# A change to a kernel

A Trainium2 kernel in Tile for eight cores. Each change is traced through the code before it is run; then its result is given, and at the end why.

## The inputs

From the reference program:

~~~python
kernel_name = 'mk_flamingo_gated_d1_seqx_r4_356c52'
~~~

The reference program's inputs, by name, type and shape, before any split over the cores:

~~~text
x: bfloat16 [32, 128, 512]
ctx_2048: bfloat16 [32, 128, 512]
g_xattn: bfloat16 [1]
g_ffn: bfloat16 [1]
L0_xattn_q_w: bfloat16 [512, 512]
L0_xattn_q_b: bfloat16 [512]
L0_xattn_k_w: bfloat16 [512, 512]
L0_xattn_k_b: bfloat16 [512]
L0_xattn_v_w: bfloat16 [512, 512]
L0_xattn_v_b: bfloat16 [512]
L0_xattn_k_img_w: bfloat16 [512, 512]
L0_xattn_k_img_b: bfloat16 [512]
L0_xattn_v_img_w: bfloat16 [512, 512]
L0_xattn_v_img_b: bfloat16 [512]
L0_xattn_o_w: bfloat16 [512, 512]
L0_xattn_o_b: bfloat16 [512]
L0_xattn_norm_q_w: bfloat16 [512]
L0_xattn_norm_k_w: bfloat16 [512]
L0_xattn_norm_k_img_w: bfloat16 [512]
L0_ffn_W_fc: bfloat16 [2048, 512]
L0_ffn_W_proj: bfloat16 [512, 2048]
~~~

## The kernel

This version passes the check below.

~~~python
from contextlib import ExitStack
import numpy as np
import concourse.tile as tile
from concourse import mybir
from concourse.libnrt import PhysicalAddress, get_dma_mask_from_physical, logical_to_physical_core_id
from concourse.masks import make_identity
F32 = mybir.dt.float32
BF16 = mybir.dt.bfloat16
U16 = mybir.dt.uint16
ALU = mybir.AluOpType
ACTF = mybir.ActivationFunctionType
AX = mybir.AxisListType
ALL = ("core_a", "core_b", "hbm")
P = 128
NB = 4
D = 512
HID = 2048
ET_ = mybir.EngineType
EPS32 = float(np.finfo(np.float32).eps)
SCALE = 1.0 / float(np.sqrt(32.0))
def input_shard_spec():
    return {
        "x": (ALL, None, None),
        "ctx_2048": (ALL, None, None),
        "L0_ffn_W_fc": (ALL, None),
        "L0_ffn_W_proj": (None, ALL),
    }
ORDER = """
ab1:D as1 sg1:D km1:x xst0 km0:s xst1 sgs1 tg1 xrs0:A xn0 xtp0 xrs1:G tg ksq1 xT0:D ksq0 xn1:D wqk qm0:s xtp1
mask1 kr0:A kn0 kr1:A kn1 xT1:D vm0:s ktp1 vc0 qsq0 ktp0 qr0:A qn0:A qtp0 kT1:A xst2 kT0:A qm1:x qT0:A xst3
qsq1 obt S0 qr1:A val1:G xrs2:A res1 M00 vm2:x ab2:D M01 M02 qn1:A M03 km3:x vc2 mtp0 neg0:D qtp1 xrs3:G ST0
ksq3 as2 qT1:A kr3:A E02 tpw1 km2:x xn2:G E03 E00 E01 xtp2 mine1:A res0 kn3 S1 ksq2 L0 rLa0 mask2 xT2:D M12
M11 rLb0 U0 send1 qm2:x M10 M13 vm1:s kr2:A aT0 mtp1 sg2:D xn3:G vc1 op0 neg1:D kn2 qsq2 ST1 xtp3 qr2:A x10
xT3:D qn2:A ktp2 qtp2 kT2:D qT2:D res2 E11 E10 E12 ktp3 qm3:x sgs2 E13 st0 S2 kT3:A M22 qsq3 val2:G rs0:G M23
M21 L1 qr3:A M20 rLa1 qn3:A U1 tpw2 rLb1 vm3:s qtp3 vc3 mtp2 yn0:G neg2:D qT3:A ytp0 aT1 ST2 yT0:D mine2:A E22
op1 E20 F01:s x11 E23 E21 R01 send2 F02:x res3 st1 S3 M33 M31 rs1:A L2 U2 M32 M30 F00:x R02 F03:s rLa2 rLb2
yn1:G aT2 H02 H01 R03 mtp3 ytp1 op2 yT1:A neg3:D x12 ST3 E30 G02:G E31 E33 E32 F10:x H03 F12:s R00 st2 R12 H00
R10 G03:G G00:D G01:D F11:x F13:s rs2:A R13 L3 R11 fs0:x H10 H12 rLa3 fb0 yn2:D rLb3 U3 G12:G H13 aT3 y00:s
sp0 ytp2 op3 H11 yT2:A ra0 x13 F21:x st3 R21 F20:s y01:x rs3:G H21 G13:G yn3 G21:D r20 G11:D ytp3 o00 G10:G
yT3:D R20 o01 F23:s R23 F33:x fs1:x e01 R33 F32:s F31:s fb1 R32 R31 sp1 H33 F30:x G33:D F22:s H23 H32 H31
y11:x ra1 G23:G r21 y10:x H20 G31:D G20:D R30 R22 H22 G32:G H30 G22:G G30:G fs3:x fs2:x y20:s o11 fb2 sp2 o10
fb3 sp3 ra2 r22 e11 o20 y21:x y30:s o21 e20 e21 ra3 r23 o30 y31:x e30 o31 e31
"""
def kernel(tc, ins, outs):
    nc = tc.nc
    out = outs[0]
    x, ctx = ins["x"], ins["ctx_2048"]
    with (
        tc.sbuf_pool(name="const", bufs=1) as cp,
        tc.sbuf_pool(name="work", bufs=2) as wp,
        tc.psum_pool(name="ps", bufs=1) as pp,
        tc.manual_schedule(engines={ET_.PE, ET_.DVE, ET_.Activation, ET_.Pool}),
    ):
        def psum(tag, shape, name, dt=F32):
            return pp.tile(shape, dt, name=name, tag=tag or "x", bufs=4)
        ctx2 = ctx.rearrange("b t d -> (b t) d")
        xv = x.rearrange("b t d -> t b d")
        ctxT = [cp.tile([P, 4, 256], BF16, name=f"ctxT{h}") for h in range(2)]
        wT = {nm: cp.tile([P, 4, 512], BF16, name="wT_" + nm) for nm in "kqvo"}
        x_sb = [cp.tile([P, 2, D], BF16, name=f"x_sb{h}") for h in range(2)]
        wf = cp.tile([P, 2, 8, 64], BF16, name="wf")
        wpj = cp.tile([P, 4, 4, 64], BF16, name="wpj")
        bias = {nm: cp.tile([P, D], BF16, name="bias_" + nm) for nm in "vo"}
        b_row = {nm: cp.tile([P, D], BF16, name="b_row_" + nm) for nm in "kq"}
        for nm in "kq":
            nc.vector.memset(b_row[nm][:], 0.0)
        nw = {nm: cp.tile([P, D], BF16, name="norm_" + nm) for nm in "kq"}
        full = {"k": "k_img", "q": "q", "v": "v_img", "o": "o"}
        def load_weight(k):
            nc.sync.dma_start_transpose(out=wT[k][:], in_=ins[f"L0_xattn_{full[k]}_w"][:, :])
        def load_row(dst, src):
            nc.sync.dma_start(out=dst[:], in_=src[None, :].to_broadcast((P, D)))
        def load_bias(k):
            load_row(bias[k], ins[f"L0_xattn_{full[k]}_b"])
        def load_ctx(h):
            nc.sync.dma_start_transpose(out=ctxT[h][:], in_=ctx2[256 * h : 256 * h + 256, :])
        def load_x(h):
            nc.sync.dma_start(out=x_sb[h][:], in_=xv[:, 2 * h : 2 * h + 2, :])
        load_ctx(0)
        nc.sync.dma_start(out=wf[:], in_=ins["L0_ffn_W_fc"].rearrange("(j p) (g e) -> p j g e", p=P, e=64))
        load_weight("k")
        nc.sync.dma_start(out=b_row["k"][0:1, :], in_=ins["L0_xattn_k_img_b"][None, :])
        load_x(0)
        load_weight("q")
        nc.sync.dma_start(out=b_row["q"][0:1, :], in_=ins["L0_xattn_q_b"][None, :])
        load_row(nw["k"], ins["L0_xattn_norm_k_img_w"])
        load_row(nw["q"], ins["L0_xattn_norm_q_w"])
        load_weight("v")
        load_bias("v")
        load_ctx(1)
        load_x(1)
        load_weight("o")
        load_bias("o")
        nc.sync.dma_start(out=wpj[:], in_=ins["L0_ffn_W_proj"].rearrange("(c p) (g e) -> p c g e", p=P, e=64))
        nc.scalar.preload_act_table_set("natural_log_exp_and_others")
        ident = cp.tile([P, P], BF16, name="ident")
        make_identity(nc, ident[:])
        g_sb = cp.tile([P, 2], BF16, name="g_sb")
        nc.gpsimd.dma_start(out=g_sb[:, 0:1], in_=ins["g_xattn"][None, :].to_broadcast((P, 1)))
        nc.gpsimd.dma_start(out=g_sb[:, 1:2], in_=ins["g_ffn"][None, :].to_broadcast((P, 1)))
        ones = cp.tile([P, P], BF16, name="ones")
        nc.vector.memset(ones[:], 1.0)
        inv32 = cp.tile([P, 1], F32, name="inv32")
        nc.vector.memset(inv32[:], 1.0 / 32.0)
        mhalf = cp.tile([P, 1], F32, name="mhalf")
        nc.vector.memset(mhalf[:], -0.5)
        eps_t = {v: cp.tile([P, 1], F32, name=f"eps{k}") for k, v in enumerate((1e-5, 1e-6, EPS32))}
        for v, t in eps_t.items():
            nc.vector.memset(t[:], v)
        Ms = []
        for b in range(NB):
            m = cp.tile([P, 4, P], BF16, name=f"M{b}")
            nc.vector.memset(m[:], 0.0)
            Ms.append(m)
        wps = psum("s", [P, 4, P], "warm")
        for k in range(9):
            nc.tensor.matmul(wps[:], lhsT=Ms[0][:, 0, :], rhs=Ms[0][:], start=True, stop=True)
        wqk_bc = cp.tile([P, D], BF16, name="wqk_bc")
        tg = cp.tile([P, 2], F32, name="tg")
        obias = cp.tile([P, D], F32, name="obias")
        x1 = [cp.tile([P, D], F32, name=f"x1_{b}") for b in range(NB)]
        xnT = [cp.tile([P, 4, P], BF16, name=f"xnT{b}") for b in range(NB)]
        kT = [cp.tile([P, 4, P], BF16, name=f"kT{b}") for b in range(NB)]
        qT = [cp.tile([P, 4, P], BF16, name=f"qT{b}") for b in range(NB)]
        V = [cp.tile([P, D], BF16, name=f"V{b}") for b in range(NB)]
        xn2T = [cp.tile([P, 4, P], BF16, name=f"xn2T{b}") for b in range(NB)]
        o_sb = [cp.tile([P, D], BF16, name=f"o_sb{b}") for b in range(NB)]
        mine1 = cp.tile([P, 2, 4, P], BF16, name="mine1")
        mine2 = cp.tile([P, 2, 4, P], BF16, name="mine2")
        every1 = cp.tile([P, 8, 1024], BF16, name="every1")
        every2 = cp.tile([P, 8, 1024], BF16, name="every2")
        W1 = every1[:].rearrange("p r (j c h) -> p r j c h", j=2, c=4)
        W2 = every2[:].rearrange("p r (j d) -> p r j d", j=2)
        def rstd_of(e, dst, src, eps, scale=1.0):
            if e == "G":
                nc.gpsimd.tensor_scalar(out=dst, in0=src, scalar1=scale, scalar2=eps, op0=ALU.mult, op1=ALU.add)
                nc.gpsimd.tensor_tensor(out=dst, in0=dst, in1=mhalf[:], op=ALU.pow)
            else:
                nc.scalar.activation(out=dst, in_=src, func=ACTF.Ln, bias=eps_t[eps][:], scale=scale)
                nc.scalar.activation(out=dst, in_=dst, func=ACTF.Exp, scale=-0.5)
        def small(name, w=1):
            return wp.tile([P, w], F32, name=name, tag=name, bufs=4)
        def copy(e, dst, src):
            if e == "A":
                nc.scalar.activation(out=dst, in_=src, func=ACTF.Copy)
            else:
                nc.vector.tensor_copy(out=dst, in_=src)
        ENG = {None: nc.vector, "D": nc.vector, "G": nc.gpsimd}
        xs = [x_sb[b // 2][:, b % 2, :] for b in range(NB)]
        steps = ORDER.split()
        T = {}
        ops = {}
        def op(f):
            ops[f.__name__] = f
            return f
        def transposed(src, t, name):
            tp = psum(t, [P, 4, P], name, BF16)
            for dk in range(4):
                nc.tensor.transpose(tp[:, dk, :], src[:, dk * P : (dk + 1) * P], ident[:])
            return tp
        def layernorm_stats(src, k):
            st = small("st", 6)
            nc.vector.bn_stats(out=st[:], in_=src)
            T[k] = small("mv", 2)
            nc.vector.bn_aggr(out=T[k][:], in_=st[:])
        def layernorm_rstd(e, k, kr):
            T[kr] = small("rs")
            rstd_of(e, T[kr][:], T[k][:, 1:2], 1e-5)
        def layernorm_apply(e, src, k, kr, kn):
            T[kn] = wp.tile([P, D], BF16, name="xn", tag="xn", bufs=3)
            ENG[e].tensor_scalar(out=T[kn][:], in0=src, scalar1=T[k][:, 0:1], scalar2=T[kr][:], op0=ALU.subtract, op1=ALU.mult)
        @op
        def wqk(b, q, e, t):
            nc.gpsimd.tensor_tensor(out=wqk_bc[:], in0=nw["k"][:], in1=nw["q"][:], op=ALU.mult)
        @op
        def tga(b, q, e, t):
            nc.scalar.activation(out=tg[:], in_=g_sb[:], func=ACTF.Exp, scale=2.0)
        @op
        def tgd(b, q, e, t):
            nc.vector.tensor_scalar(out=tg[:], in0=tg[:], scalar1=1.0, scalar2=None, op0=ALU.add)
            nc.vector.reciprocal(out=tg[:], in_=tg[:])
            nc.vector.tensor_scalar(out=tg[:], in0=tg[:], scalar1=-2.0, scalar2=1.0, op0=ALU.mult, op1=ALU.add)
        @op
        def obt(b, q, e, t):
            nc.vector.tensor_scalar(out=obias[:], in0=bias["o"][:], scalar1=tg[:, 0:1], scalar2=None, op0=ALU.mult)
        @op
        def res(b, q, e, t):
            nc.gpsimd.tensor_tensor(out=x1[b][:], in0=xs[b], in1=obias[:], op=ALU.add)
        wsh = {1: wf, 2: wpj}
        mine = {1: mine1, 2: mine2}
        def bc(t):
            return t[:].unsqueeze(2).to_broadcast((P, 16, 64))
        def w3(k):
            return wsh[k][:].rearrange("p a g e -> p (a g) e")
        def w_part(e, k, nm, func, keep, put):
            T[nm, k] = wp.tile([P, 16, 64], BF16, name=nm, tag=nm, bufs=2)
            if e == "D":
                src, dst = w3(k).bitcast(U16), T[nm, k][:].bitcast(U16)
                nc.vector.tensor_scalar(out=dst, in0=src, scalar1=keep, scalar2=put, op0=ALU.bitwise_and, op1=ALU.bitwise_or)
            else:
                nc.scalar.activation(out=T[nm, k][:], in_=w3(k), func=func)
        @op
        def ab(k, q, e, t):
            w_part(e, k, "ab", ACTF.Abs, 0x7FFF, 0)
        @op
        def sg(k, q, e, t):
            w_part(e, k, "sg", ACTF.Sign, 0x8000, 0x3F80)
        @op
        def wscale(k, q, e, t):
            asum = small("asum", 16)
            nc.vector.tensor_reduce(out=asum[:], in_=w3(k), axis=AX.X, op=ALU.add, apply_absolute_value=True)
            T["sc", k] = wp.tile([P, 16], BF16, name="sc", tag="sc", bufs=2)
            nc.vector.tensor_scalar(out=T["sc", k][:], in0=asum[:], scalar1=1.0 / 64.0, scalar2=1e-8, op0=ALU.mult, op1=ALU.max)
            T["th", k] = small("th", 16)
            nc.vector.tensor_scalar(out=T["th", k][:], in0=T["sc", k][:], scalar1=0.501953125, scalar2=None, op0=ALU.mult)
        @op
        def mask(k, q, e, t):
            ENG[e].tensor_tensor(out=T["ab", k][:], in0=T["ab", k][:], in1=bc(T["th", k]), op=ALU.is_gt)
        @op
        def sgs(k, q, e, t):
            nc.gpsimd.tensor_tensor(out=T["sg", k][:], in0=T["sg", k][:], in1=bc(T["sc", k]), op=ALU.mult)
        @op
        def val(k, q, e, t):
            ENG[e].tensor_tensor(out=T["ab", k][:], in0=T["ab", k][:], in1=T["sg", k][:], op=ALU.mult)
        @op
        def tpw(k, q, e, t):
            qv = T["ab", k][:].rearrange("p (j g) e -> p j (g e)", j=4 if k == 2 else 2)
            T["tpw", k] = psum(t, [P, 2, 4, P], "tpw", BF16)
            for j in range(2):
                for c in range(4):
                    src = qv[:, c, j * P : (j + 1) * P] if k == 2 else qv[:, j, c * P : (c + 1) * P]
                    nc.tensor.transpose(T["tpw", k][:, j, c, :], src, ident[:])
        @op
        def minew(k, q, e, t):
            copy(e, mine[k][:], T["tpw", k][:])
        @op
        def send(k, q, e, t):
            every = every1 if k == 1 else every2
            if k == 1:
                shared = [every1, every2, *rcv.values()]
                T["cc"] = outer.enter_context(tc.collective(replica_groups=[list(range(8))], shared_outs=[t[:] for t in shared], sems=2 + len(pieces)))
                T["sem"] = dict(zip(pieces, T["cc"].sems[2:]))
            cc = T["cc"]
            cc.remote_dma_broadcast_einops(every[:], mine[k][:].rearrange("p j c h -> p (j c h)"), remote_sem=cc.sems[k - 1], repeat="R p f -> S p R f")
            cc.wait_inc(cc.sems[k - 1], 16, acquire=[every[:]])
        @op
        def xst(b, q, e, t):
            layernorm_stats(xs[b], ("xmv", b))
        @op
        def xrs(b, q, e, t):
            layernorm_rstd(e, ("xmv", b), ("xrs", b))
        @op
        def xn(b, q, e, t):
            layernorm_apply(e, xs[b], ("xmv", b), ("xrs", b), ("xn", b))
        @op
        def xtp(b, q, e, t):
            T["xtp", b] = transposed(T["xn", b], t, "xtp")
        @op
        def xT(b, q, e, t):
            copy(e, xnT[b][:], T["xtp", b][:])
        def proj(k, src, b, t):
            T[k + "m", b] = ps = psum(t, [P, 512], k + "m")
            on_pe = f"{k}c{b}" not in steps
            if on_pe:
                nc.tensor.matmul(ps[:], lhsT=ones[:], rhs=b_row[k][:], start=True, stop=False)
            for dk in range(4):
                nc.tensor.matmul(ps[:], lhsT=src[:, dk, :], rhs=wT[k][:, dk, :], start=dk == 0 and not on_pe, stop=dk == 3)
            T[k, b] = ps
        def ctx_of(b):
            return ctxT[b // 2][:, :, (b % 2) * P : (b % 2 + 1) * P]
        @op
        def km(b, q, e, t):
            proj("k", ctx_of(b), b, t)
        @op
        def qm(b, q, e, t):
            proj("q", xnT[b], b, t)
        def add_bias(k, b):
            T[k, b] = wp.tile([P, D], BF16, name=k + "c", tag="kqc", bufs=4)
            nc.vector.tensor_tensor(out=T[k, b][:], in0=T[k + "m", b][:], in1=bias[k][:], op=ALU.add)
        @op
        def kc(b, q, e, t):
            add_bias("k", b)
        @op
        def qc(b, q, e, t):
            add_bias("q", b)
        def sumsq(k, b):
            sq = wp.tile([P, D], BF16, name="sq", tag="sq", bufs=2)
            T["ss" + k, b] = small("ssq")
            nc.scalar.activation(out=sq[:], in_=T[k, b][:], func=ACTF.Square, accum_out=T["ss" + k, b][:])
        @op
        def ksq(b, q, e, t):
            sumsq("k", b)
        @op
        def qsq(b, q, e, t):
            sumsq("q", b)
        @op
        def kr(b, q, e, t):
            rstd_of(e, T["ssk", b][:], T["ssk", b][:], 1e-6, 1.0 / D)
        @op
        def qr(b, q, e, t):
            rstd_of(e, T["ssq", b][:], T["ssq", b][:], 1e-6, 1.0 / D)
        @op
        def kw(b, q, e, t):
            T["kw", b] = wp.tile([P, D], BF16, name="kw", tag="kw", bufs=2)
            nc.gpsimd.tensor_tensor(out=T["kw", b][:], in0=T["k", b][:], in1=wqk_bc[:], op=ALU.mult)
        def normed(e, k, b, src):
            dst = T[k + "n", b] = wp.tile([P, D], BF16, name="kqn", tag="kqn", bufs=4)
            if e == "A":
                nc.scalar.activation(out=dst[:], in_=src[:], func=ACTF.Copy, scale=T["ss" + k, b][:])
            else:
                nc.vector.tensor_scalar(out=dst[:], in0=src[:], scalar1=T["ss" + k, b][:], scalar2=None, op0=ALU.mult)
        @op
        def kn(b, q, e, t):
            if ("kw", b) in T:
                normed(e, "k", b, T["kw", b])
            else:
                T["kn", b] = wp.tile([P, D], BF16, name="kqn", tag="kqn", bufs=4)
                nc.vector.scalar_tensor_tensor(out=T["kn", b][:], in0=T["k", b][:], scalar=T["ssk", b][:], in1=wqk_bc[:], op0=ALU.mult, op1=ALU.mult)
        @op
        def qn(b, q, e, t):
            normed(e, "q", b, T["q", b])
        @op
        def ktp(b, q, e, t):
            T["ktp", b] = transposed(T["kn", b], t, "ktp")
        @op
        def qtp(b, q, e, t):
            T["qtp", b] = transposed(T["qn", b], t, "qtp")
        @op
        def kTo(b, q, e, t):
            copy(e, kT[b][:], T["ktp", b][:])
        @op
        def qTo(b, q, e, t):
            copy(e, qT[b][:], T["qtp", b][:])
        @op
        def vm(b, q, e, t):
            T["vm", b] = psum(t, [P, 512], "vm")
            for dk in range(4):
                nc.tensor.matmul(T["vm", b][:], lhsT=ctx_of(b)[:, dk, :], rhs=wT["v"][:, dk, :], start=dk == 0, stop=dk == 3)
        @op
        def vc(b, q, e, t):
            nc.vector.tensor_tensor(out=V[b][:], in0=T["vm", b][:], in1=bias["v"][:], op=ALU.add)
        @op
        def S(b, q, e, t):
            T["S", b] = [psum("s", [P, 4, P], "S") for _ in range(4)]
            for ob in range(4):
                for i in range(4):
                    r = slice(32 * i, 32 * i + 32)
                    nc.tensor.matmul(T["S", b][i][:, ob, :], lhsT=qT[b][r, ob, :], rhs=kT[b][r, ob, :], start=True, stop=True, tile_position=(32 * i, 0))
        @op
        def M(b, i, e, t):
            nc.vector.tensor_reduce(out=Ms[b][:, :, 32 * i : 32 * i + 1], in_=T["S", b][i][:], axis=AX.X, op=ALU.max, negate=True)
        @op
        def mtp(b, q, e, t):
            T["mtp", b] = psum(t, [P, 4, P], "mtp", BF16)
            for ob in range(4):
                nc.tensor.transpose(T["mtp", b][:, ob, :], Ms[b][:, ob, :], ident[:])
        @op
        def neg(b, q, e, t):
            T["neg", b] = wp.tile([P, 4, P], BF16, name="negm", tag="negm", bufs=2)
            copy(e, T["neg", b][:], T["mtp", b][:])
        @op
        def ST(b, q, e, t):
            T["E", b] = wp.tile([P, 4, 4, P], BF16, name="E", tag="E", bufs=2)
            T["ST", b] = sts = [psum("s", [P, 4, P], "ST") for _ in range(4)]
            for i in range(4):
                nc.tensor.matmul(sts[i][:], lhsT=ones[32 * i : 32 * i + 1, :], rhs=T["neg", b][32 * i : 32 * i + 1, :, :], start=True, stop=False, tile_position=(32 * i, 0), skip_group_check=True)
            for ob in range(4):
                for i in range(4):
                    r = slice(32 * i, 32 * i + 32)
                    nc.tensor.matmul(sts[i][:, ob, :], lhsT=kT[b][r, ob, :], rhs=qT[b][r, ob, :], start=False, stop=True, tile_position=(32 * i, 0), skip_group_check=True)
        @op
        def E(b, i, e, t):
            nc.scalar.activation(out=T["E", b][:, i], in_=T["ST", b][i][:], func=ACTF.Exp, scale=SCALE)
        @op
        def L(b, q, e, t):
            T["L", b] = psum(t, [P, 4, P], "L")
            for i in range(4):
                nc.tensor.matmul(T["L", b][32 * i : 32 * i + 32, :, :], lhsT=ones[:, 0:32], rhs=T["E", b][:, i], start=True, stop=True, tile_position=(0, 32 * i))
        @op
        def U(b, q, e, t):
            T["U", b] = psum(t, [P, 4, P], "U")
            for ob in range(4):
                for i in range(4):
                    hd = ob * 4 + i
                    nc.tensor.matmul(T["U", b][32 * i : 32 * i + 32, ob, :], lhsT=V[b][:, 32 * hd : 32 * hd + 32], rhs=T["E", b][:, i, ob, :], start=True, stop=True, tile_position=(0, 32 * i))
        @op
        def rLa(b, q, e, t):
            T["rL", b] = wp.tile([P, 4, P], F32, name="rL", tag="rL", bufs=2)
            nc.scalar.activation(out=T["rL", b][:], in_=T["L", b][:], func=ACTF.Ln)
        @op
        def rLb(b, q, e, t):
            nc.scalar.activation(out=T["rL", b][:], in_=T["rL", b][:], func=ACTF.Exp, scale=-1.0)
        @op
        def aT(b, q, e, t):
            T["aT", b] = wp.tile([P, 4, P], BF16, name="aT", tag="aT", bufs=2)
            nc.vector.tensor_tensor(out=T["aT", b][:], in0=T["U", b][:], in1=T["rL", b][:], op=ALU.mult)
        @op
        def opj(b, q, e, t):
            T["op", b] = psum(t, [P, 512], "op")
            for ob in range(4):
                nc.tensor.matmul(T["op", b][:], lhsT=T["aT", b][:, ob, :], rhs=wT["o"][:, ob, :], start=ob == 0, stop=ob == 3)
        @op
        def x1o(b, q, e, t):
            nc.vector.scalar_tensor_tensor(out=x1[b][:], in0=T["op", b][:], scalar=tg[:, 0:1], in1=x1[b][:], op0=ALU.mult, op1=ALU.add)
        @op
        def st(b, q, e, t):
            layernorm_stats(x1[b][:], ("mv", b))
        @op
        def rs(b, q, e, t):
            layernorm_rstd(e, ("mv", b), ("rs", b))
        @op
        def yn(b, q, e, t):
            layernorm_apply(e, x1[b][:], ("mv", b), ("rs", b), ("yn", b))
        @op
        def ytp(b, q, e, t):
            T["ytp", b] = transposed(T["yn", b], t, "ytp")
        @op
        def yT(b, q, e, t):
            copy(e, xn2T[b][:], T["ytp", b][:])
        @op
        def F(b, q, e, t):
            if ("h", b) not in T:
                T["h", b] = wp.tile([P, 16, P], BF16, name="h", tag="h", bufs=4)
                T["h2", b] = wp.tile([P, 16, P], BF16, name="h2", tag="h2", bufs=3)
            T["F", b, q] = psum(t, [P, 4, P], "F")
            for k in range(4):
                kk = 4 * q + k
                for dk in range(4):
                    nc.tensor.matmul(T["F", b, q][:, k, :], lhsT=W1[:, kk // 2, kk % 2, dk, :], rhs=xn2T[b][:, dk, :], start=dk == 0, stop=dk == 3)
        @op
        def R(b, q, e, t):
            T["R", b, q] = wp.tile([P, 4, P], BF16, name="hr", tag="hr", bufs=3)
            nc.scalar.activation(out=T["R", b, q][:], in_=T["F", b, q][:], func=ACTF.Relu)
        @op
        def H(b, q, e, t):
            nc.vector.tensor_tensor(out=T["h", b][:, 4 * q : 4 * q + 4, :], in0=T["R", b, q][:], in1=T["R", b, q][:], op=ALU.mult)
        @op
        def G(b, q, e, t):
            h = T["h", b][:, 4 * q : 4 * q + 4, :]
            ENG[e].tensor_tensor(out=T["h2", b][:, 4 * q : 4 * q + 4, :], in0=h, in1=h, op=ALU.mult)
        @op
        def fs(b, q, e, t):
            T["fs", b] = psum(t, [P, P], "fs")
            for k in range(16):
                g = k % 4
                nc.tensor.matmul(T["fs", b][32 * g : 32 * g + 32, :], lhsT=ones[:, 0:32], rhs=T["h2", b][:, k, :], start=k < 4, stop=k >= 12, tile_position=(0, 32 * g))
        @op
        def fb(b, q, e, t):
            T["fb", b] = wp.tile([P, P], F32, name="fb", tag="fb", bufs=2)
            nc.vector.tensor_copy(out=T["fb", b][:], in_=T["fs", b][:])
        @op
        def sp(b, q, e, t):
            T["sp", b] = psum(t, [P, 1], "sp")
            nc.tensor.matmul(T["sp", b][:], lhsT=T["fb", b][:], rhs=inv32[:], start=True, stop=True)
        @op
        def ra(b, q, e, t):
            T["r2", b] = small("r2")
            rstd_of("A", T["r2", b][:], T["sp", b][:], EPS32, 1.0 / HID)
        @op
        def r2(b, q, e, t):
            nc.vector.tensor_tensor(out=T["r2", b][:], in0=T["r2", b][:], in1=tg[:, 1:2], op=ALU.mult)
        @op
        def y(b, c, e, t):
            T["y", b, c] = psum(t, [P, 256], "y")
            for kk in range(16):
                nc.tensor.matmul(T["y", b, c][:], lhsT=T["h", b][:, kk, :], rhs=W2[:, kk // 2, kk % 2, 256 * c : 256 * c + 256], start=kk == 0, stop=kk == 15)
        @op
        def o(b, c, e, t):
            sl = slice(256 * c, 256 * c + 256)
            nc.vector.scalar_tensor_tensor(out=o_sb[b][:, sl], in0=T["y", b, c][:], scalar=T["r2", b][:], in1=x1[b][:, sl], op0=ALU.mult, op1=ALU.add)
        pieces = {(0, 1): (0, D), (1, 1): (0, D), (2, 0): (0, 256), (2, 1): (256, 512), (3, 0): (0, 256), (3, 1): (256, 512)}
        rcv = {k: cp.tile([P, 7, hi - lo], BF16, name=f"rcv{k[0]}{k[1]}") for k, (lo, hi) in pieces.items()}
        outv = out.rearrange("(r b) t d -> t r b d", r=8)
        @op
        def emit(b, c, e, t):
            lo, hi = pieces[b, c]
            cc, sm, dst = T["cc"], T["sem"][b, c], rcv[b, c]
            (nc.scalar if b == 3 else nc.sync).dma_start(out=outv[:, 0, b, lo:hi], in_=o_sb[b][:, lo:hi])
            for arm in tc.SwitchCoreId([ET_.Pool, ET_.SP], n=128):
                rank = arm.logical % 8
                phys = [logical_to_physical_core_id(arm.logical - rank + r, arm.node_id_4, trn_type="TRN2") for r in range(8)]
                assert phys[rank] == arm.pa.phys
                masks = [get_dma_mask_from_physical(phys[r], phys[0]) for r in range(8)]
                if rank:
                    pa = PhysicalAddress.from_phys(phys[0], node_id=arm.node_id_4)
                    cc.remote_dma(dst[:, rank - 1, :], o_sb[b][:, lo:hi], remote_sem=sm, pid=pa.pnc, routing_id=pa.rid, dma_engine_mask=masks[rank])
                else:
                    if "entered" not in T or T["entered"] == (b, c):
                        T["entered"] = (b, c)
                        cc.wait_entry_barrier(synchronizes=[r[:] for r in rcv.values()])
                    cc.wait_inc(sm, sum(bin(m).count("1") for m in masks[1:]), acquire=[dst[:]])
                    nc.sync.dma_start(out=outv[:, 1:8, b, lo:hi], in_=dst[:])
        alias = {"as": "wscale", "mine": "minew", "kT": "kTo", "qT": "qTo", "op": "opj", "x1": "x1o", "e": "emit"}
        whole = {"wqk": "wqk", "tg1": "tga", "tg": "tgd", "obt": "obt"}
        outer = ExitStack()
        for step in steps:
            nm, *opt = step.split(":")
            eng = next((v for v in opt if v in "DAG"), None)
            tag = next((v for v in opt if v in ("x", "s")), None)
            if nm in whole:
                ops[whole[nm]](0, 0, eng, tag)
                continue
            base = max((k for k in [*ops, *alias] if nm.startswith(k) and nm[len(k) :].isdigit()), key=len)
            idx = [int(v) for v in nm[len(base) :]]
            ops[alias.get(base, base)](idx[0], idx[1] if len(idx) > 1 else 0, eng, tag)
        outer.close()
~~~

## The check

Each version is built for the chip and then run in the instruction-level simulator with its race detector on. The run must end, and the outputs must be finite and agree with the reference within bounds. A version can fail by a data race, a semaphore race, a deadlock, NaN or inf, wrong values, a read of memory that it has not written, or a refusal by the build. The simulator fills memory that was never written with NaN and refuses most reads of bytes that still belong to an earlier tile. Tile gives a tile its slot at its first write; tiles of one tag take their slots in the order in which the code first writes them, while other ready work may be reordered; a deadlock over slots is found when the kernel is built.

## Change 1, to the kernel above

~~~diff
--- before.py
+++ after.py
@@ -17,6 +17,7 @@
 HID = 2048
 ET_ = mybir.EngineType
 EPS32 = float(np.finfo(np.float32).eps)
+LAST_PARTS = 2
 SCALE = 1.0 / float(np.sqrt(32.0))
 def input_shard_spec():
     return {
@@ -26,20 +27,21 @@
         "L0_ffn_W_proj": (None, ALL),
     }
 ORDER = """
-ab1:D as1 sg1:D km1:x xst0 km0:s xst1 sgs1 tg1 xrs0:A xn0 xtp0 xrs1:G tg ksq1 xT0:D ksq0 xn1:D wqk qm0:s xtp1
-mask1 kr0:A kn0 kr1:A kn1 xT1:D vm0:s ktp1 vc0 qsq0 ktp0 qr0:A qn0:A qtp0 kT1:A xst2 kT0:A qm1:x qT0:A xst3
-qsq1 obt S0 qr1:A val1:G xrs2:A res1 M00 vm2:x ab2:D M01 M02 qn1:A M03 km3:x vc2 mtp0 neg0:D qtp1 xrs3:G ST0
-ksq3 as2 qT1:A kr3:A E02 tpw1 km2:x xn2:G E03 E00 E01 xtp2 mine1:A res0 kn3 S1 ksq2 L0 rLa0 mask2 xT2:D M12
-M11 rLb0 U0 send1 qm2:x M10 M13 vm1:s kr2:A aT0 mtp1 sg2:D xn3:G vc1 op0 neg1:D kn2 qsq2 ST1 xtp3 qr2:A x10
-xT3:D qn2:A ktp2 qtp2 kT2:D qT2:D res2 E11 E10 E12 ktp3 qm3:x sgs2 E13 st0 S2 kT3:A M22 qsq3 val2:G rs0:G M23
-M21 L1 qr3:A M20 rLa1 qn3:A U1 tpw2 rLb1 vm3:s qtp3 vc3 mtp2 yn0:G neg2:D qT3:A ytp0 aT1 ST2 yT0:D mine2:A E22
-op1 E20 F01:s x11 E23 E21 R01 send2 F02:x res3 st1 S3 M33 M31 rs1:A L2 U2 M32 M30 F00:x R02 F03:s rLa2 rLb2
-yn1:G aT2 H02 H01 R03 mtp3 ytp1 op2 yT1:A neg3:D x12 ST3 E30 G02:G E31 E33 E32 F10:x H03 F12:s R00 st2 R12 H00
-R10 G03:G G00:D G01:D F11:x F13:s rs2:A R13 L3 R11 fs0:x H10 H12 rLa3 fb0 yn2:D rLb3 U3 G12:G H13 aT3 y00:s
-sp0 ytp2 op3 H11 yT2:A ra0 x13 F21:x st3 R21 F20:s y01:x rs3:G H21 G13:G yn3 G21:D r20 G11:D ytp3 o00 G10:G
-yT3:D R20 o01 F23:s R23 F33:x fs1:x e01 R33 F32:s F31:s fb1 R32 R31 sp1 H33 F30:x G33:D F22:s H23 H32 H31
-y11:x ra1 G23:G r21 y10:x H20 G31:D G20:D R30 R22 H22 G32:G H30 G22:G G30:G fs3:x fs2:x y20:s o11 fb2 sp2 o10
-fb3 sp3 ra2 r22 e11 o20 y21:x y30:s o21 e20 e21 ra3 r23 o30 y31:x e30 o31 e31
+xst1 xst0 xrs1:G xn1:D xrs0:A xn0 xtp0 xtp1 xst2 km0:s tg1 xrs2:G xst3 km1:x ab1:A tg xn2:D xT0:D xrs3:G sg1:A
+xT1:A xtp2 km2:x as1 kc1 mask1 ksq0 obt qm0:x xT2:A ksq1 qm2:s kr0:G wqk qsq0 qr0:A qm1:x qn0:A kn0 xn3:G qc2
+kr1:A ktp0 kc2 kT0:A qtp0 xtp3 qT0:D kw1 qsq1 ab2:D sg2:D xT3:A S0 M01 km3:x M00 qsq2 qr1:A qn1:A qr2:A kn1:A
+kw2 res3 M03 M02 ksq2 kc3 res0 sgs1 qm3:x qtp1 mtp0 neg0:D qT1:D as2 qc3 ktp1 kT1:A ST0 E01 E00 E03 mask2 E02
+S1 kr2:A ksq3 M13 L0 vm0:x M12 M11 res2 val1:G rLa0 M10 vm1:x kr3:G mtp1 qsq3 kn2:A qr3:A ktp2 qn3:A rLb0
+qn2:A vc0 U0 neg1:D ST1 vc1 res1 aT0 tpw1 mine1:D kT2:D E13 qtp2 sgs2 kw3 E10 E11 E12 op0 qT2:D send1 S2 x10
+M22 M21 L1 M20 M23 kn3:A vm2:x rLa1 vc2 val2:G vm3:x rLb1 mtp2 neg2:D U1 ktp3 ST2 st0 aT1 qtp3 kT3:A tpw2 vc3
+rs0:G op1 yn0:D ytp0 E20 E22 qT3:D x11 E21 E23 st1 S3 yT0:A L2 rs1:G M31 M32 U2 yn1:D rLa2 F02:x F00:s R02:A
+rLb2 M33 mine2:A M30 R00:A ytp1 yT1:D aT2 H00:G F01:x mtp3 neg3:A F10:x R01:A ST3 E31 E30 E33 E32 H02:D op2
+F13:s F03:x G00:D L3 x12 H01:D G01:D st2 U3 send2 rs2:G rLa3 G02:D F12:s F11:x R03:D rLb3 R10:A yn2:D R13:A
+H10:G H13:G H03:G G03:G aT3 ytp2 op3 R12:D yT2:D R11:A F23:x F21:s F20:x fs0:x H12:D x13 st3 rs3:A G12:G G10:D
+yn3 ytp3 R23:A fb0 G13:D H11:G H23:G G23:D yT3:A F22:x R22:A F30:x R21:A F31:s R31:A F33:s sp0 R30:D R33:A
+R20:D F32:x ra0 y00:s H21:D H30:D H31:D H22:G G30:G G31:D y01:s H33:D y10:x H20:D G21:G G33:D R32:A G11:G r20
+G22:D H32:D G20:D fs2:x fs1:x G32:D fs3:s o00 y20:s o01 e01 fb2 fb3 sp2 fb1 ra2 sp1 ra1 r22 sp3 y11:s o20
+y21:x r21 y30:s ra3 o10 e20 e10 o11 o21 r23 o30 y31:x e11 e21 e30 o31 e31
 """
 def kernel(tc, ins, outs):
     nc = tc.nc
@@ -60,7 +62,7 @@
         x_sb = [cp.tile([P, 2, D], BF16, name=f"x_sb{h}") for h in range(2)]
         wf = cp.tile([P, 2, 8, 64], BF16, name="wf")
         wpj = cp.tile([P, 4, 4, 64], BF16, name="wpj")
-        bias = {nm: cp.tile([P, D], BF16, name="bias_" + nm) for nm in "vo"}
+        bias = {nm: cp.tile([P, D], BF16, name="bias_" + nm) for nm in "kvoq"}
         b_row = {nm: cp.tile([P, D], BF16, name="b_row_" + nm) for nm in "kq"}
         for nm in "kq":
             nc.vector.memset(b_row[nm][:], 0.0)
@@ -76,25 +78,27 @@
             nc.sync.dma_start_transpose(out=ctxT[h][:], in_=ctx2[256 * h : 256 * h + 256, :])
         def load_x(h):
             nc.sync.dma_start(out=x_sb[h][:], in_=xv[:, 2 * h : 2 * h + 2, :])
+        load_x(0)
+        load_weight("k")
+        load_x(1)
         load_ctx(0)
         nc.sync.dma_start(out=wf[:], in_=ins["L0_ffn_W_fc"].rearrange("(j p) (g e) -> p j g e", p=P, e=64))
-        load_weight("k")
-        nc.sync.dma_start(out=b_row["k"][0:1, :], in_=ins["L0_xattn_k_img_b"][None, :])
-        load_x(0)
+        load_ctx(1)
         load_weight("q")
-        nc.sync.dma_start(out=b_row["q"][0:1, :], in_=ins["L0_xattn_q_b"][None, :])
+        load_bias("k")
         load_row(nw["k"], ins["L0_xattn_norm_k_img_w"])
         load_row(nw["q"], ins["L0_xattn_norm_q_w"])
+        load_bias("v")
+        load_bias("o")
+        load_bias("q")
+        nc.sync.dma_start(out=wpj[:], in_=ins["L0_ffn_W_proj"].rearrange("(c p) (g e) -> p c g e", p=P, e=64))
+        load_weight("o")
         load_weight("v")
-        load_bias("v")
-        load_ctx(1)
-        load_x(1)
-        load_weight("o")
-        load_bias("o")
-        nc.sync.dma_start(out=wpj[:], in_=ins["L0_ffn_W_proj"].rearrange("(c p) (g e) -> p c g e", p=P, e=64))
         nc.scalar.preload_act_table_set("natural_log_exp_and_others")
+        nc.gpsimd.dma_start(out=b_row["k"][0:1, :], in_=ins["L0_xattn_k_img_b"][None, :])
         ident = cp.tile([P, P], BF16, name="ident")
         make_identity(nc, ident[:])
+        nc.gpsimd.dma_start(out=b_row["q"][0:1, :], in_=ins["L0_xattn_q_b"][None, :])
         g_sb = cp.tile([P, 2], BF16, name="g_sb")
         nc.gpsimd.dma_start(out=g_sb[:, 0:1], in_=ins["g_xattn"][None, :].to_broadcast((P, 1)))
         nc.gpsimd.dma_start(out=g_sb[:, 1:2], in_=ins["g_ffn"][None, :].to_broadcast((P, 1)))
@@ -123,7 +127,6 @@
         kT = [cp.tile([P, 4, P], BF16, name=f"kT{b}") for b in range(NB)]
         qT = [cp.tile([P, 4, P], BF16, name=f"qT{b}") for b in range(NB)]
         V = [cp.tile([P, D], BF16, name=f"V{b}") for b in range(NB)]
-        xn2T = [cp.tile([P, 4, P], BF16, name=f"xn2T{b}") for b in range(NB)]
         o_sb = [cp.tile([P, D], BF16, name=f"o_sb{b}") for b in range(NB)]
         mine1 = cp.tile([P, 2, 4, P], BF16, name="mine1")
         mine2 = cp.tile([P, 2, 4, P], BF16, name="mine2")
@@ -238,8 +241,8 @@
             every = every1 if k == 1 else every2
             if k == 1:
                 shared = [every1, every2, *rcv.values()]
-                T["cc"] = outer.enter_context(tc.collective(replica_groups=[list(range(8))], shared_outs=[t[:] for t in shared], sems=2 + len(pieces)))
-                T["sem"] = dict(zip(pieces, T["cc"].sems[2:]))
+                T["cc"] = outer.enter_context(tc.collective(replica_groups=[list(range(8))], shared_outs=[t[:] for t in shared], sems=2 + len(lanes)))
+                T["sem"] = dict(zip(lanes, T["cc"].sems[2:]))
             cc = T["cc"]
             cc.remote_dma_broadcast_einops(every[:], mine[k][:].rearrange("p j c h -> p (j c h)"), remote_sem=cc.sems[k - 1], repeat="R p f -> S p R f")
             cc.wait_inc(cc.sems[k - 1], 16, acquire=[every[:]])
@@ -275,7 +278,7 @@
         def qm(b, q, e, t):
             proj("q", xnT[b], b, t)
         def add_bias(k, b):
-            T[k, b] = wp.tile([P, D], BF16, name=k + "c", tag="kqc", bufs=4)
+            T[k, b] = wp.tile([P, D], BF16, name=k + "c", tag="kqc", bufs=5)
             nc.vector.tensor_tensor(out=T[k, b][:], in0=T[k + "m", b][:], in1=bias[k][:], op=ALU.add)
         @op
         def kc(b, q, e, t):
@@ -284,7 +287,7 @@
         def qc(b, q, e, t):
             add_bias("q", b)
         def sumsq(k, b):
-            sq = wp.tile([P, D], BF16, name="sq", tag="sq", bufs=2)
+            sq = wp.tile([P, D], BF16, name="sq", tag="sq", bufs=1)
             T["ss" + k, b] = small("ssq")
             nc.scalar.activation(out=sq[:], in_=T[k, b][:], func=ACTF.Square, accum_out=T["ss" + k, b][:])
         @op
@@ -301,7 +304,7 @@
             rstd_of(e, T["ssq", b][:], T["ssq", b][:], 1e-6, 1.0 / D)
         @op
         def kw(b, q, e, t):
-            T["kw", b] = wp.tile([P, D], BF16, name="kw", tag="kw", bufs=2)
+            T["kw", b] = wp.tile([P, D], BF16, name="kw", tag="kqc", bufs=5)
             nc.gpsimd.tensor_tensor(out=T["kw", b][:], in0=T["k", b][:], in1=wqk_bc[:], op=ALU.mult)
         def normed(e, k, b, src):
             dst = T[k + "n", b] = wp.tile([P, D], BF16, name="kqn", tag="kqn", bufs=4)
@@ -360,7 +363,7 @@
             copy(e, T["neg", b][:], T["mtp", b][:])
         @op
         def ST(b, q, e, t):
-            T["E", b] = wp.tile([P, 4, 4, P], BF16, name="E", tag="E", bufs=2)
+            T["E", b] = wp.tile([P, 4, 4, P], BF16, name="E", tag="eh", bufs=6)
             T["ST", b] = sts = [psum("s", [P, 4, P], "ST") for _ in range(4)]
             for i in range(4):
                 nc.tensor.matmul(sts[i][:], lhsT=ones[32 * i : 32 * i + 1, :], rhs=T["neg", b][32 * i : 32 * i + 1, :, :], start=True, stop=False, tile_position=(32 * i, 0), skip_group_check=True)
@@ -416,28 +419,31 @@
             T["ytp", b] = transposed(T["yn", b], t, "ytp")
         @op
         def yT(b, q, e, t):
-            copy(e, xn2T[b][:], T["ytp", b][:])
+            copy(e, xnT[b][:], T["ytp", b][:])
         @op
         def F(b, q, e, t):
             if ("h", b) not in T:
                 T["h", b] = wp.tile([P, 16, P], BF16, name="h", tag="h", bufs=4)
-                T["h2", b] = wp.tile([P, 16, P], BF16, name="h2", tag="h2", bufs=3)
+                T["h2", b] = wp.tile([P, 16, P], BF16, name="h2", tag="eh", bufs=6)
             T["F", b, q] = psum(t, [P, 4, P], "F")
             for k in range(4):
                 kk = 4 * q + k
                 for dk in range(4):
-                    nc.tensor.matmul(T["F", b, q][:, k, :], lhsT=W1[:, kk // 2, kk % 2, dk, :], rhs=xn2T[b][:, dk, :], start=dk == 0, stop=dk == 3)
+                    nc.tensor.matmul(T["F", b, q][:, k, :], lhsT=W1[:, kk // 2, kk % 2, dk, :], rhs=xnT[b][:, dk, :], start=dk == 0, stop=dk == 3)
+        def quarter(b, q):
+            return T["h", b][:, 4 * q : 4 * q + 4, :]
         @op
         def R(b, q, e, t):
-            T["R", b, q] = wp.tile([P, 4, P], BF16, name="hr", tag="hr", bufs=3)
-            nc.scalar.activation(out=T["R", b, q][:], in_=T["F", b, q][:], func=ACTF.Relu)
+            if e == "D":
+                nc.vector.tensor_scalar(out=quarter(b, q), in0=T["F", b, q][:], scalar1=0.0, scalar2=None, op0=ALU.max)
+            else:
+                nc.scalar.activation(out=quarter(b, q), in_=T["F", b, q][:], func=ACTF.Relu)
         @op
         def H(b, q, e, t):
-            nc.vector.tensor_tensor(out=T["h", b][:, 4 * q : 4 * q + 4, :], in0=T["R", b, q][:], in1=T["R", b, q][:], op=ALU.mult)
+            ENG[e].tensor_tensor(out=quarter(b, q), in0=quarter(b, q), in1=quarter(b, q), op=ALU.mult)
         @op
         def G(b, q, e, t):
-            h = T["h", b][:, 4 * q : 4 * q + 4, :]
-            ENG[e].tensor_tensor(out=T["h2", b][:, 4 * q : 4 * q + 4, :], in0=h, in1=h, op=ALU.mult)
+            ENG[e].tensor_tensor(out=T["h2", b][:, 4 * q : 4 * q + 4, :], in0=quarter(b, q), in1=quarter(b, q), op=ALU.mult)
         @op
         def fs(b, q, e, t):
             T["fs", b] = psum(t, [P, P], "fs")
@@ -468,28 +474,33 @@
         def o(b, c, e, t):
             sl = slice(256 * c, 256 * c + 256)
             nc.vector.scalar_tensor_tensor(out=o_sb[b][:, sl], in0=T["y", b, c][:], scalar=T["r2", b][:], in1=x1[b][:, sl], op0=ALU.mult, op1=ALU.add)
-        pieces = {(0, 1): (0, D), (1, 1): (0, D), (2, 0): (0, 256), (2, 1): (256, 512), (3, 0): (0, 256), (3, 1): (256, 512)}
+        pieces = {(b, c): (256 * c if b else 0, 256 * c + 256) for b in range(NB) for c in range(2) if b or c}
         rcv = {k: cp.tile([P, 7, hi - lo], BF16, name=f"rcv{k[0]}{k[1]}") for k, (lo, hi) in pieces.items()}
         outv = out.rearrange("(r b) t d -> t r b d", r=8)
+        last = tuple(int(v) for v in steps[-1][1:3])
+        parts = {k: [slice(P * i // n, P * (i + 1) // n) for i in range(n)] for k in pieces for n in [LAST_PARTS if k == last else 1]}
+        lanes = [(k, i) for k in pieces for i in range(len(parts[k]))]
         @op
         def emit(b, c, e, t):
             lo, hi = pieces[b, c]
-            cc, sm, dst = T["cc"], T["sem"][b, c], rcv[b, c]
-            (nc.scalar if b == 3 else nc.sync).dma_start(out=outv[:, 0, b, lo:hi], in_=o_sb[b][:, lo:hi])
+            cc, dst = T["cc"], rcv[b, c]
+            own = nc.gpsimd if (b, c) == last else nc.sync
+            own.dma_start(out=outv[:, 0, b, lo:hi], in_=o_sb[b][:, lo:hi])
             for arm in tc.SwitchCoreId([ET_.Pool, ET_.SP], n=128):
                 rank = arm.logical % 8
                 phys = [logical_to_physical_core_id(arm.logical - rank + r, arm.node_id_4, trn_type="TRN2") for r in range(8)]
                 assert phys[rank] == arm.pa.phys
                 masks = [get_dma_mask_from_physical(phys[r], phys[0]) for r in range(8)]
-                if rank:
-                    pa = PhysicalAddress.from_phys(phys[0], node_id=arm.node_id_4)
-                    cc.remote_dma(dst[:, rank - 1, :], o_sb[b][:, lo:hi], remote_sem=sm, pid=pa.pnc, routing_id=pa.rid, dma_engine_mask=masks[rank])
-                else:
-                    if "entered" not in T or T["entered"] == (b, c):
-                        T["entered"] = (b, c)
-                        cc.wait_entry_barrier(synchronizes=[r[:] for r in rcv.values()])
-                    cc.wait_inc(sm, sum(bin(m).count("1") for m in masks[1:]), acquire=[dst[:]])
-                    nc.sync.dma_start(out=outv[:, 1:8, b, lo:hi], in_=dst[:])
+                if rank == 0 and T.setdefault("entered", (b, c)) == (b, c):
+                    cc.wait_entry_barrier(synchronizes=[r[:] for r in rcv.values()])
+                for i, rows in enumerate(parts[b, c]):
+                    sm = T["sem"][(b, c), i]
+                    if rank:
+                        pa = PhysicalAddress.from_phys(phys[0], node_id=arm.node_id_4)
+                        cc.remote_dma(dst[rows, rank - 1, :], o_sb[b][rows, lo:hi], remote_sem=sm, pid=pa.pnc, routing_id=pa.rid, dma_engine_mask=masks[rank])
+                    else:
+                        cc.wait_inc(sm, sum(bin(m).count("1") for m in masks[1:]), acquire=[dst[rows]])
+                        nc.sync.dma_start(out=outv[rows, 1:8, b, lo:hi], in_=dst[rows])
         alias = {"as": "wscale", "mine": "minew", "kT": "kTo", "qT": "qTo", "op": "opj", "x1": "x1o", "e": "emit"}
         whole = {"wqk": "wqk", "tg1": "tga", "tg": "tgd", "obt": "obt"}
         outer = ExitStack()
~~~

### Trace

1. Hunks in order.
- LAST_PARTS = 2 is added.
- ORDER is rewritten: all engine orders, the "x" and "s" PSUM tags, new kc/qc/kw steps, new e10.
- bias gains "k" and "q". Loads are reordered, and the b_row loads move to gpsimd.
- xn2T is removed; yT and F use xnT.
- The semaphore count becomes 2 + len(lanes).
- kqc goes to 5 bufs and takes kw; sq goes to 1; E and h2 share "eh" with 6.
- R writes h directly, H works in place, and R and H get engine choices.
- pieces, parts, lanes and emit change: seven pieces, the last one in two row halves.

2. Names and first writers. Does every k or q projection get its bias exactly once? `on_pe = f"{k}c{b}" not in steps`: steps hold kc1, kc2, kc3, qc2, qc3. So k0, q0 and q1 use the ones/b_row matmul, and the others use `bias[k]`, which load_bias("k") and load_bias("q") fill. b_row is memset on DVE and then row 0 is loaded by gpsimd; the overlap gives Tile the order. Each kc or qc stands before its ksq/qsq, kw and n steps (kc1, ksq1, kw1, kn1; qc2, qsq2, qn2). kn0 has no kw, so it takes the DVE branch with T["k", 0] in PSUM, which is legal. kw reads SBUF only, because k1..k3 are the copied tiles, so GpSimd never touches PSUM.

3. PSUM tag "x", four slots: does any allocation find four tiles live whose readers come later?
- First stretch: xtp0, xtp1, km1; xT0 and xT1 free two; xtp2, km2; kc1 frees; qm0; xT2 frees; qm1 gives {km2, qm0, qm1}. After qn0, ktp0 makes three. qtp0 and xtp3 give {qm1, qtp0, xtp3}.
- Middle: L0, vm0, rLa0 frees L0, vm1, mtp1, ktp2: four live. Then vc0 frees vm0 before U0, four again; neg1, vc1 and aT0 free three before tpw1.
- Later: vm3, ktp3, qtp3, tpw2 with U1 freed by aT1 and ktp3 by kT3; then vc3, op1, ytp0 give {qtp3, tpw2, op1, ytp0}, four. qT3 and x11 free two before L2.
- FFN: F10, op2, F03, L3 are four; x12 frees op2 before U3; rLa3 frees L3 before F11. Then op3, F23, F20, fs0 are four; x13 frees op3 before ytp3.
- End: y10, sp3, y21, then y31 after o10.
Four is reached and never exceeded.

4. Tag "s". km0 and qm2 are drained by kn0 and qc2 before S0. M00..M03 precede ST0, E00..E03 precede S1, and the same holds through S3. F00:s comes when only M31 and M32 have read S3. If F00 had to wait for S3[0], that needs M30 on DVE; ahead of M30 stand yn1 and M33, and neither needs F00. ACT's R02 needs F02 only. So it may be a delay, but no cycle. ST3 follows R00 and M30; F13 follows all of E3. Later y00, y01 and fs3 are three live; o00 frees one for y20.

5. SBUF tags.
- kqc (5), in write order kc1, qc2, kc2, kw1, kw2, kc3, qc3, kw3: at kw1 four are live, kw1 ends kc1, kn1 ends kw1. At qc3 {qc2, kw2, kc3, qc3} are live, kc2 having ended at ksq2. At kw3 only kc3 is left beside it.
- eh (6): E0..E3 first written by E01, E13, E20, E31, then h2 of 0 by G00. E0..E2 end with U0, U1, U2, so E3 and four h2 make at most five.
- ssq (4): qsq2, ksq2, ksq3, qsq3 is the maximum, since ksq1 and qsq1 end at kn1 and qn1.
- fb (2): fb2 and fb3 are live, then sp2 precedes fb1, so the slot opens.
- sq with one slot is written by ACT alone and read by nothing.
Growth per partition: bias +2 KiB, kqc +1, eh +4 against the old 8 + 12, xn2T −4, hr −3, kw −2, sq −1. rcv stays 28672 bytes (7168 + 6·3584). The total shrinks.

6. xnT reuse: does yT overwrite data that a q projection still wants? qm0 to qm3 are all emitted by line 4, yT0 first on line 8. The shared tile gives the write-after-read edge, and each F comes after its yT (F02 after yT0, F10 after yT1, F23 after yT2, F30 after yT3; F23, F21, F20 and F22 have b = 2). Closed.

7. R, H, G on h. For every quarter the order R, H, G, fs was followed: for example R32, H32, G32, fs3, and R11, H11, G11, fs1. y00 follows H00..H03, y10 follows H12 and H11, y20 follows H20, y30 follows H32. G reads the squared value as before, and h is bf16 as hr was. `op0=ALU.max` on DVE from PSUM into SBUF is legal, and H and G on GpSimd read only SBUF.

8. Weights: sg1:A gives Sign, zero at zero, where the bit form gives one. mask is `is_gt` against a positive threshold (floor 1e-8), so that product is zero either way. The Trainium skill says the back end loads a table before an activation needing one. as1, mask1, sgs1, val1, tpw1 are ordered; so are their second versions. send1 precedes F02 and send2 precedes y00. res0..res3 stand before x10..x13, obt before res3.

9. emit. Keys: (0,1) covers 0:512; the others are 256-wide halves, so all columns are sent once. All seven e steps appear after their o steps. `steps[-1]` is e31, so last = (3, 1) and rows are 0:64 and 64:128: eight lanes, ten semaphores, indices 2..9 in the zip. Could the two halves satisfy each other's wait? Each has its own `sm`, and the seven senders' mask bits are summed per half, so a full count means that half alone. Does a 64-row transfer post the same number of increments? remote_dma is given the same mask; 64 rows divide by any power-of-two engine count. Its internals are not printed.

10. Barrier: `T.setdefault("entered", (b, c))` is set at e01 and equals it in every rank-0 arm of e01 only, before any wait, covering all rcv. Senders and receivers use the same emit order (01, 20, 10, 11, 21, 30, 31). The last own store moves to gpsimd: a plain DMA, SBUF to DRAM, no cast, to out columns that no other DMA writes.

11. Transposes all remain on nc.sync, one stream, so the two-stream corruption named by the Trainium skill is not opened.

12. Weighing: no slot tag exceeds its bufs, no read precedes its writer, and no semaphore is shared between lanes. The riskiest new access is the half-row receive `dst[rows]`, closed by the separate `T["sem"][(b, c), i]` and its full mask count. The forecast is a pass, with remaining doubt on the helper's handling of partial rows.

Verdict before the run: it passes the check (chance of passing: 83 in 100).

### Result

The version passed the check.

## Why change 1 passed

A near version deadlocked:

~~~text
concourse.bass_interp.DeadlockException: Deadlock detected!
Tile hr_1289 (needed by I-1290, InstActivation from kernel.py::439) is waiting for a slot of tag 'hr' (without tag= or offset=, a tile's tag is its name) of pool 'work' (bufs=3); all of that tag's slots are held by hr_1247, hr_1266, hr_1287.
If the tiles on a line above must be live at the same time, raise bufs= for their tag or give some of them another tag.
Core 0, ins I-1292, InstTensorScalarPtr from kernel.py::437 deadlocked waiting for instruction I-1290, InstActivation from kernel.py::439 to start in instruction I-1292
[cut]
~~~

From that version to this one (the hunks that bear on the fault; 3 others are left out):

~~~diff
--- before.py
+++ after.py
@@ -431,18 +431,18 @@
                 for dk in range(4):
                     nc.tensor.matmul(T["F", b, q][:, k, :], lhsT=W1[:, kk // 2, kk % 2, dk, :], rhs=xnT[b][:, dk, :], start=dk == 0, stop=dk == 3)
+        def quarter(b, q):
+            return T["h", b][:, 4 * q : 4 * q + 4, :]
         @op
         def R(b, q, e, t):
-            T["R", b, q] = wp.tile([P, 4, P], BF16, name="hr", tag="hr", bufs=3)
             if e == "D":
-                nc.vector.tensor_scalar(out=T["R", b, q][:], in0=T["F", b, q][:], scalar1=0.0, scalar2=None, op0=ALU.max)
+                nc.vector.tensor_scalar(out=quarter(b, q), in0=T["F", b, q][:], scalar1=0.0, scalar2=None, op0=ALU.max)
             else:
-                nc.scalar.activation(out=T["R", b, q][:], in_=T["F", b, q][:], func=ACTF.Relu)
+                nc.scalar.activation(out=quarter(b, q), in_=T["F", b, q][:], func=ACTF.Relu)
         @op
         def H(b, q, e, t):
-            ENG[e].tensor_tensor(out=T["h", b][:, 4 * q : 4 * q + 4, :], in0=T["R", b, q][:], in1=T["R", b, q][:], op=ALU.mult)
+            ENG[e].tensor_tensor(out=quarter(b, q), in0=quarter(b, q), in1=quarter(b, q), op=ALU.mult)
         @op
         def G(b, q, e, t):
-            h = T["h", b][:, 4 * q : 4 * q + 4, :]
-            ENG[e].tensor_tensor(out=T["h2", b][:, 4 * q : 4 * q + 4, :], in0=h, in1=h, op=ALU.mult)
+            ENG[e].tensor_tensor(out=T["h2", b][:, 4 * q : 4 * q + 4, :], in0=quarter(b, q), in1=quarter(b, q), op=ALU.mult)
         @op
         def fs(b, q, e, t):
~~~

The risk is the cluster `R22:A`, `R21:A`, `R31:A`, `R30:D`, `R33:A`, `R20:D` in ORDER, with `H21:D H30:D H31:D` behind `R20:D` on DVE.

In the near version each R first-writes an `hr` tile of three slots and its H frees it. `H22:G` can run early on Pool, so R22's slot comes back. The numbering fits the ORDER printed above: each R uses one number for its tile and one for its instruction, F31 and F33 use 17 each and sp0 uses two. So `hr_1247`, `hr_1266` and `hr_1287` belong to R21, R31 and R30, I-1290 is R33 on ACT and I-1292 is R20 on DVE. R33 wants a fourth slot. Those three slots are freed by H21, H31 and H30, all behind R20 on DVE, and R20 waits for I-1290 to start, as the message says. The cycle is closed; the build finds it, so no program exists.

Here R writes `quarter(b, q)` of `T["h", b]`, tag "h" with `bufs=4` for four batches. The first R of a batch takes that batch's `h` slot, and with four slots for four batches one is always free, so no R waits for an H to free a slot. H squares in place. The rule is given with the check and borne out by the message: tiles of one tag take slots in first-write order. In the starting kernel `hr` also had three slots, but every R ran on ACT, so no R on DVE stood ahead of its H steps.

On a chip. No chip run of this version is shown, and a pass in the simulator leaves that open.

The trace in hindsight. The forecast was right. Step 7 decided it: R, H and G work on `h` itself, and every quarter keeps the order R, H, G, fs. The trace counted `hr` only as 3 KiB saved in step 5 and never asked whether R on two engines could jam a three-slot tag, so the main risk was closed without being named. One detail of step 8 is loose: the floor of 1e-8 is that of the scale `sc`, and the threshold `th` is 0.501953125 times it, still positive, so the step's conclusion stands. The run settles the doubts in steps 3 to 5 about four-slot "x" and "s" tags and the pooled "eh" tag. Step 9's doubt about 64-row transfers rested on unprinted `remote_dma` code; the simulator run accepted it.

To carry over. When a pooled intermediate is written by instructions on two engines, list for each engine which steps free its slots and check that none stands behind a writer waiting for its turn at that tag; in-place writes to a tile with a slot per batch remove that wait.
